# A change to a kernel

A Trainium2 kernel in raw Bass. Each change is traced through the code before it is run; then its result is given, and at the end why.

## The inputs

From the reference program:

~~~python
kernel_name = 'mk_gnn_resnorm_d4_gnn_r8_3c7a00'
~~~

The reference program's inputs, by name, type and shape:

~~~text
x: float32 [6250, 128]
src: int32 [100000]
dst: int32 [100000]
edge_attr_8: float32 [100000, 8]
edge_weight: float32 [100000]
L0_gnn_W1: float32 [128, 128]
L0_gnn_b1: float32 [128]
L0_gnn_W2: float32 [128, 128]
L0_gnn_b2: float32 [128]
L0_gnn_W3: float32 [128, 128]
L0_gnn_b3: float32 [128]
L0_gnn_Wl: float32 [128, 128]
L0_gnn_bl: float32 [128]
L1_gnn_W1_self: float32 [128, 128]
L1_gnn_W1_neigh: float32 [128, 128]
L1_gnn_b1: float32 [128]
L1_gnn_W2_self: float32 [128, 128]
L1_gnn_W2_neigh: float32 [128, 128]
L1_gnn_b2: float32 [128]
L2_gnn_enc_w1: float32 [128, 128]
L2_gnn_enc_b1: float32 [128]
L2_gnn_enc_w2: float32 [128, 128]
L2_gnn_enc_b2: float32 [128]
L2_gnn_conv_w: float32 [5, 128, 128]
L2_gnn_gru_wih: float32 [384, 128]
L2_gnn_gru_whh: float32 [384, 128]
L2_gnn_gru_bih: float32 [384]
L2_gnn_gru_bhh: float32 [384]
L2_gnn_dec_w1: float32 [128, 128]
L2_gnn_dec_b1: float32 [128]
L2_gnn_dec_w2: float32 [128, 128]
L2_gnn_dec_b2: float32 [128]
L3_gnn_W: float32 [128, 128]
L3_gnn_b: float32 [128]
~~~

## The kernel

This version passes the check below. Parts that the changes do not touch are left out, as marked.

~~~python
from collections import namedtuple
from contextlib import ExitStack, contextmanager
import concourse.bass as bass
from concourse import mybir
F32, BF16, F16 = mybir.dt.float32, mybir.dt.bfloat16, mybir.dt.float16
I32, U16 = mybir.dt.int32, mybir.dt.uint16
ALU, ACT, AX = mybir.AluOpType, mybir.ActivationFunctionType, mybir.AxisListType.X
ds = bass.ds
P = 128
D = 128
N = 6250
E = 100000
CHUNKS = -(-N // P)
NP = CHUNKS * P
TAIL = N - (CHUNKS - 1) * P
STEPS = 5
EPS = 1e-5
ARENA = 49000
TB = 16
B = P * TB
NB = -(-E // B)
TILES = NB * TB
EDGES = TILES * P
EQ_PAIR = (TB + 1) * P
EQ_FAR = TB * P
EQ_SLOT = EQ_FAR * (TB // 2 + 1)
DUMP = NP * NP
SPARE = 2 * P * TB
ZONES = 24
PER_BATCH = 16 * TB
HALF_UP = (CHUNKS + 1) // 2
KEY_BIT = 0x20000000
BANK = 512
UC = 4
UNITS = -(-CHUNKS // UC)
PAD = UNITS * UC
BLOCKS = UNITS
SWEEPS = ((0, 4, 0), (4, 3, 4), (7, 3, 0), (10, 3, 4))
SPLIT = len(SWEEPS) - 1
SLOT = 4 * BANK
LAP = 8
LAPS = (CHUNKS - 1) // LAP
USED0 = LAP
LN_SCALE = 1024.0
LN_BOUND = 11.5
WEIGHTS = ("W1", "W2", "W3T", "Wl", "W1s", "W1n", "W2s", "W2n", "E1T", "E2T", "D1T", "D2T", "L3W",
           "wihT0", "wihT1", "wihT2", "whhT0", "whhT1", "whhT2", "cT0", "cT1", "cT2", "cT3", "cT4")
ROWS = ("b1", "b2", "bl", "sb1", "sb2", "db2", "b4")
COLS = ("b3", "eb1", "eb2", "bi0", "bi1", "bi2", "bh0", "bh1", "bh2", "db1")
def block_width(b):
    return min(BANK, NP - b * BANK)
def walk(eng, lead, main, after):
    lead(0, 0)
    main(0, 0)
    with eng.Fori(0, (UNITS - 1) // 2) as i:
        for q in (1, 0):
            j = 2 * i + (2 - q)
            lead(j, q)
            after(2 * i + (1 - q), 1 - q)
            main(j, q)
    after(UNITS - 1, 0)
def nothing(j, q):
    pass
class Count:
    def __init__(self, eng, sem):
        self.eng, self.sem, self.n, self.over = eng, sem, 0, None
    def mark(self, ins):
        ins.then_inc(self.sem, 1)
        self.n += 1
    def value(self, back=0):
        n = self.n - back
        return n if self.over is None else self.over[0] * self.over[1] + n
    def wait(self, back=0):
        self.eng.wait_ge(self.sem, self.value(back))
    @contextmanager
    def loop(self, start, end, per):
        base = self.n
        with self.eng.Fori(start, end) as i:
            self.over, self.n = (i, per), base - start * per
            yield i
            assert self.n == base - start * per + per, (self.n, base, per)
        self.over, self.n = None, base + (end - start) * per
Programs = namedtuple("Programs", "sync scalar gpsimd vector tensor")
def carve(arena):
    at = [0]
    def take(parts, shape, dtype):
        size = 1
        for s in shape:
            size *= s
        words = -(-size * (2 if dtype in (BF16, F16, U16) else 4) // 32) * 8
        ap = arena[0:parts, at[0]:at[0] + words]
        at[0] += words
        assert at[0] <= arena.shape[1], at[0]
        if dtype != F32:
            ap = ap.bitcast(dtype)
        ap = ap[:, 0:size]
        if len(shape) > 1:
            names = "abcd"[:len(shape)]
            ap = ap.rearrange(f"p ({' '.join(names)}) -> p {' '.join(names)}",
                              **{n: s for n, s in zip(names, shape)})
        return ap
    return take, at
def build_adjacency(nc, io, sems, persist, take, at, psum, c_added):
    W_adj, C_adj, keys = (io[k] for k in ("W_adj", "C_adj", "keys"))
    idx, cnt, deg, ident, zero, wsum = (persist[k] for k in ("idx", "cnt", "deg", "ident", "zero", "wsum"))
# ... lines 106 to 108 left out
    psD = psum[:, 3, :]
    psZ, psN, psR = psum[0:NB, 4, 0:P], psum[0:NB, 5, 0:P], psum[0:SPLIT, 6, 0:NB]
    psF, psL = psum[0:1, 7, 0:NB], psum[0:1, 7, P:P + NB]
    Eq = take(P, [2, EQ_SLOT], BF16)
    end = at[0]
    at[0] -= EQ_SLOT // 2
    ends = take(P, [2, TILES], I32)
    w, rest = take(P, [TILES], F32), take(P, [TILES], F32)
    cell, tmp = (take(P, [TILES], I32) for _ in range(2))
    row_ends = take(P, [2, TILES], I32)
    row_key, row_tmp = take(P, [TILES], I32), take(P, [TILES], I32)
    dst_f = take(P, [TILES], F32)
    far, near_ = take(P, [NB], F32), take(P, [NB], F32)
    farthest, nearest, order = take(NB, [1], F32), take(NB, [1], F32), take(NB, [1], F32)
    reach, meets, meets2, landed_by = (take(1, [2, NB], F32) if i == 0 else take(1, [NB - 1], F32) for i in range(4))
    limits, needed = take(NB, [SPLIT], F32), take(NB, [SPLIT], F32)
    last_of = take(SPLIT, [1], F32)
    at[0] = end
    key, flip, spare = (take(P, [TILES], I32) for _ in range(3))
    spare0 = take(P, [2 * TB], I32)
    dlo, dhi = take(P, [TILES], BF16), take(P, [TILES], BF16)
    V = take(P, [TILES, 4], BF16)
    ones = take(P, [16], BF16)
    ramp, rampb = take(P, [P], F32), take(P, [P], BF16)
    pcol = take(P, [1], F32)
    upto = take(P, [P], BF16)
    krow = take(P, [2, B], F32)
    Et = take(P, [2, TB, P], BF16)
    ohl, ohh, ohv = take(P, [2, TB, P], BF16), take(P, [2, TB, CHUNKS], BF16), take(P, [2, TB, 4, CHUNKS], BF16)
    total, more = take(P, [2, TB], F32), take(P, [TB], F32)
    mask = take(P, [TB], I32)
    names = "rows_in edges_in ramps ident_set zero_set key_set keys_out far_set far_turned zones_set row_used " \
            "equal_set own_set batch_counted cell_set dve_step merged hot_set dump_zeroed x_pad_set needed_set needed_turned"
    s = {n: sems(n) for n in names.split()}
    row_in = [sems(f"row_in{i}") for i in range(2)]
    w_zeroed = [sems(f"w_zeroed{i}") for i in range(2)]
    c_zeroed = [sems(f"c_zeroed{i}") for i in range(2)]
    loaded = persist["loaded"]
    def row_start(j):
        return j * EQ_PAIR if j < TB // 2 else (TB - 1 - j) * EQ_PAIR + (j + 1) * P
    def block_of(j, i):
        at = row_start(j) + (i - j) * P
        return slice(at, at + P)
    def own_at(i):
        return i if i < TB // 2 else TB // 2 + TB - 1 - i
    def sync(sp):
        sp.wait_ge(s["zero_set"], 1)
        sp.wait_ge(s["keys_out"], 16)
        W_rows = W_adj[0:DUMP, :].rearrange("(c p k) o -> p c (k o)", p=P, k=NP)
        halves = ((0, HALF_UP), (HALF_UP, CHUNKS))
        C_rows = C_adj[0:DUMP, :].rearrange("(c p k) o -> p c (k o)", p=P, k=NP)
        z16 = zero.bitcast(F16)
        sp.dma_start(W_adj[DUMP:DUMP + SPARE, :].rearrange("(p c) o -> p (c o)", c=2 * TB),
                     zero[:, 0:2 * TB]).then_inc(s["dump_zeroed"], 16)
        sp.dma_start(C_adj[DUMP:DUMP + SPARE, :].rearrange("(p c) o -> p (c o)", c=2 * TB),
                     z16[:, 0:2 * TB]).then_inc(s["dump_zeroed"], 16)
        for z in range(BLOCKS):
            at_, width = z * BANK, block_width(z)
# ... lines 167 to 173 left out
        for u in range(2):
            sp.wait_ge(w_zeroed[u], 16 * BLOCKS)
            sp.wait_ge(c_zeroed[u], 16 * BLOCKS)
        sp.wait_ge(s["batch_counted"], 1)
        x, x_nm = io["x"], persist["x_nm"]
        sp.dma_start(x_nm[:, 0:CHUNKS - 1, :],
                     x[0:(CHUNKS - 1) * P, :].rearrange("(c p) f -> p c f", p=P)).then_inc(loaded, 16)
        sp.wait_ge(s["x_pad_set"], 1)
        sp.dma_start(x_nm[0:TAIL, CHUNKS - 1, :], x[(CHUNKS - 1) * P:, :]).then_inc(loaded, 16)
        sp.dma_start(persist["weights"], io["weights"].rearrange("w p f -> p w f")).then_inc(loaded, 16)
        sp.dma_start(persist["rows"], io["rows"].rearrange("r f -> (r f)").unsqueeze(0)
                     .to_broadcast([P, len(ROWS) * D]).rearrange("p (r f) -> p r f", f=D)).then_inc(loaded, 16)
        sp.dma_start(persist["cols"], io["cols"]).then_inc(loaded, 16)
    def scalar(act):
        for to, of in ((row_ends[:, 0, :], io["src"]), (row_ends[:, 1, :], io["dst"])):
            act.dma_start(to, of.rearrange("(p t) -> p t", t=TILES)).then_inc(s["rows_in"], 16)
        for to, of in ((ends[:, 1, :], io["dst_t"]), (ends[:, 0, :], io["src_t"]), (w, io["ew_t"])):
            act.dma_start(to, of).then_inc(s["edges_in"], 16)
        act.wait_ge(s["key_set"], 1)
        act.dma_start(keys.rearrange("(p t) -> p t", t=TILES), row_key).then_inc(s["keys_out"], 16)
        act.wait_ge(s["keys_out"], 16)
        rows = keys.rearrange("(b e) -> b e", e=B)
        for b in range(NB):
            if b >= 2:
                act.wait_ge(s["row_used"], b - 1)
            act.dma_start(krow[:, b % 2, :].bitcast(I32),
                          rows[b:b + 1, :].to_broadcast([P, B])).then_inc(row_in[b % 2], 16)
    def gpsimd(pool):
        for to, step in ((ramp, 0), (pcol, 1)):
            pool.iota(to, [[1, to.shape[1]]], base=0, channel_multiplier=step,
                      allow_small_or_imprecise_dtypes=True).then_inc(s["ramps"], 1)
        pool.iota(spare0, [[1, 2 * TB]], base=0, channel_multiplier=2 * TB).then_inc(s["ramps"], 1)
        pool.iota(rest, [[P, TILES]], base=0, channel_multiplier=1,
                  allow_small_or_imprecise_dtypes=True).then_inc(s["ramps"], 1)
        pool.memset(pool_tick, 0.0).then_inc(s["ramps"], 1)
        pool.iota(order, [[0, 1]], base=1, channel_multiplier=1,
                  allow_small_or_imprecise_dtypes=True).then_inc(s["ramps"], 1)
        pool.iota(landed_by, [[PER_BATCH, NB // 2], [0, 2]], base=0, channel_multiplier=0,
                  allow_small_or_imprecise_dtypes=True).then_inc(s["ramps"], 1)
        for k, (first, n, _) in enumerate(SWEEPS[:SPLIT]):
            pool.memset(limits[:, k:k + 1], float((first + n) * BANK)).then_inc(s["ramps"], 1)
        pool.wait_ge(s["ramps"], 7 + SPLIT)
        pool.memset(ident, 1.0).then_inc(s["ident_set"], 1)
        pool.wait_ge(s["ident_set"], 1)
        pool.affine_select(out=ident, in_=ident, compare_op=ALU.is_equal, fill=0.0, base=0,
                           pattern=[[-1, P]], channel_multiplier=1).then_inc(s["ident_set"], 1)
        pool.wait_ge(s["dump_zeroed"], 32)
        pool.wait_ge(s["zones_set"], 1)
        for b in range(NB):
            if b <= ZONES:
                zeroed = 16 * BLOCKS if b == ZONES else \
                    pool.value_load(zones[b:b + 1, 0:1], min_val=16, max_val=16 * BLOCKS)
                for u in range(2):
                    pool.wait_ge(w_zeroed[u], zeroed)
                    if b == ZONES:
                        pool.wait_ge(c_zeroed[u], zeroed)
                waited(pool, pool_tick, ticked, b + max(0, b - 3))
            pool.wait_ge(s["cell_set"], b + 1)
            batches_before(pool, w_added, flight, flight_set, pool_tick, ticked, b, min(b, ZONES) + 1)
            for j in range(TB):
                add_column(pool, W_adj, idx, wsum, b * TB + j).then_inc(w_added[b % 2], 16)
    def vector(dve):
        step = Count(dve, s["dve_step"])
        def link(ins):
            step.mark(ins)
            step.wait()
        dve.memset(zero, 0.0).then_inc(s["zero_set"], 1)
        dve.memset(persist["x_nm"][:, CHUNKS - 1:, :].rearrange("p a b -> p (a b)"), 0.0).then_inc(s["x_pad_set"], 1)
        def cells(to, of_src, of_dst, high, keep_high=None, keep_low=None):
            link(dve.tensor_scalar(to, of_src, float(CHUNKS), None, ALU.mult))
            link(dve.tensor_scalar(high, of_dst, 7, None, ALU.logical_shift_right))
            if keep_high is not None:
                dve.tensor_copy(keep_high, high)
            link(dve.tensor_tensor(to, to, high, ALU.add))
            link(dve.tensor_scalar(to, to, 7, None, ALU.logical_shift_left))
            link(dve.tensor_scalar(high, of_dst, P - 1, None, ALU.bitwise_and))
            if keep_low is not None:
                dve.tensor_copy(keep_low, high)
            link(dve.tensor_tensor(to, to, high, ALU.bitwise_or))
        dve.wait_ge(s["rows_in"], 32)
        cells(row_key, row_ends[:, 0, :], row_ends[:, 1, :], row_tmp)
        dve.tensor_scalar(row_key, row_key, KEY_BIT, None, ALU.bitwise_or).then_inc(s["key_set"], 1)
        dve.wait_ge(s["edges_in"], 48)
        link(dve.tensor_copy(dst_f, ends[:, 1, :]))
        dve.tensor_reduce(far, dst_f.rearrange("p (b j) -> p b j", j=TB), AX, ALU.max) \
            .then_inc(s["far_set"], 1)
        dve.tensor_reduce(near_, dst_f.rearrange("p (b j) -> p b j", j=TB), AX, ALU.min) \
            .then_inc(s["far_set"], 1)
        cells(cell, ends[:, 0, :], ends[:, 1, :], tmp, dhi, dlo)
        dve.tensor_scalar(key, cell, KEY_BIT, None, ALU.bitwise_or)
        dve.wait_ge(s["ramps"], 7 + SPLIT)
        dve.wait_ge(s["far_turned"], 2)
        dve.tensor_reduce(farthest, psZ, AX, ALU.max).then_inc(s["needed_set"], 1)
        link(dve.tensor_reduce(nearest, psN, AX, ALU.min))
        dve.tensor_scalar(needed, limits, nearest[:, 0:1], order[:, 0:1], ALU.is_gt, ALU.mult) \
            .then_inc(s["needed_set"], 1)
        link(dve.tensor_copy(zones, farthest))
        link(dve.tensor_scalar(zones, zones, 9, None, ALU.logical_shift_right))
        dve.tensor_scalar(zones, zones, 16.0, 16.0, ALU.mult, ALU.add).then_inc(s["zones_set"], 1)
        dve.wait_ge(s["ramps"], 7 + SPLIT)
        dve.tensor_scalar(V[:, :, 3], rest, E - 0.5, None, ALU.is_lt)
        link(dve.tensor_scalar(spare0, spare0, DUMP, None, ALU.bitwise_or))
        pairs = NB // 2
        dve.tensor_copy(spare[:, 0:2 * pairs * TB].bitcast(U16).rearrange("p (b j) -> p b j", j=4 * TB),
                        spare0.bitcast(U16).unsqueeze(1).to_broadcast([P, pairs, 4 * TB]))
        link(dve.tensor_copy(spare[:, 2 * pairs * TB:].bitcast(U16), spare0[:, 0:TB].bitcast(U16)))
        dve.tensor_tensor(flip, cell, spare, ALU.bitwise_xor)
        link(dve.tensor_copy(V[:, :, 0], w))
        link(dve.tensor_tensor(rest, w, V[:, :, 0], ALU.subtract))
        link(dve.tensor_copy(V[:, :, 1], rest))
# ... lines 284 to 288 left out
        keyf = key.bitcast(F32)
        dve.wait_ge(s["needed_turned"], 3)
        link(dve.tensor_copy(reach[:, 0, :], psF))
        link(dve.tensor_copy(reach[:, 1, :], psL))
# ... lines 293 to 302 left out
        link(dve.tensor_scalar(ready, ready, 1, None, ALU.logical_shift_right))
        dve.tensor_scalar(ready, ready, float(PER_BATCH), None, ALU.mult).then_inc(persist["ready_set"], 1)
        def compare(b, slot):
            dve.wait_ge(row_in[slot], 16 * (b // 2 + 1))
            if b >= 2:
                dve.wait_ge(s["batch_counted"], b - 1)
            for j in range(TB):
                at = row_start(j)
                ins = dve.tensor_scalar(Eq[:, slot, at:at + (TB - j) * P], krow[:, slot, j * P:],
                                        keyf[:, b * TB + j:b * TB + j + 1], None, ALU.is_equal, ALU.add,
                                        accum_out=total[:, slot, j:j + 1])
            ins.then_inc(s["row_used"], 1)
            dve.tensor_tensor(ohl[:, slot], rampb.unsqueeze(1).to_broadcast([P, TB, P]),
                              dlo[:, b * TB:(b + 1) * TB].unsqueeze(2).to_broadcast([P, TB, P]), ALU.is_equal)
            dve.tensor_tensor(ohh[:, slot], rampb[:, 0:CHUNKS].unsqueeze(1).to_broadcast([P, TB, CHUNKS]),
                              dhi[:, b * TB:(b + 1) * TB].unsqueeze(2).to_broadcast([P, TB, CHUNKS]),
                              ALU.is_equal).then_inc(s["hot_set"], 1)
            dve.wait_ge(s["row_used"], b + 1)
            half = TB // 2
            near = Eq[:, slot, 0:half * EQ_PAIR].rearrange("p (r f) -> p r f", f=EQ_PAIR)[:, :, 0:P]
            far = Eq[:, slot, EQ_FAR:EQ_FAR * (half + 1)].rearrange("p (r f) -> p r f", f=EQ_FAR)[:, :, 0:P]
            for first, own in ((0, near), (half, far)):
                dve.tensor_tensor(Et[:, slot, first:first + half, :], own,
                                  upto.unsqueeze(1).to_broadcast([P, half, P]), ALU.mult)
            dve.wait_ge(s["hot_set"], b + 1)
            dve.tensor_tensor(ohv[:, slot], ohh[:, slot].unsqueeze(2).to_broadcast([P, TB, 4, CHUNKS]),
                              V[:, b * TB:(b + 1) * TB, :].unsqueeze(3).to_broadcast([P, TB, 4, CHUNKS]),
                              ALU.mult).then_inc(s["equal_set"], 1)
        def merge(b, slot):
            dve.wait_ge(s["batch_counted"], b + 1)
            sums = psS[:, slot, 0:TB * 5].rearrange("p (i c) -> p i c", c=5)
            at = slice(b * TB, (b + 1) * TB)
            dve.tensor_reduce(wsum[:, at], sums[:, :, 0:3], AX, ALU.add)
            dve.tensor_copy(cnt[:, at], sums[:, :, 3])
            dve.scalar_tensor_tensor(out=more, in0=sums[:, :, 4], scalar=-1.0, in1=total[:, slot, :], op0=ALU.mult,
                                     op1=ALU.add).then_inc(s["merged"], 1)
            dve.wait_ge(s["merged"], 3 * b + 1)
            dve.tensor_scalar(mask, more, 0.0, -1.0, ALU.is_equal, ALU.mult).then_inc(s["merged"], 1)
            dve.wait_ge(s["merged"], 3 * b + 2)
            dve.tensor_tensor(mask, mask, flip[:, at], ALU.bitwise_and).then_inc(s["merged"], 1)
            dve.wait_ge(s["merged"], 3 * b + 3)
            dve.tensor_tensor(idx[:, at], mask, spare[:, at], ALU.bitwise_xor).then_inc(s["cell_set"], 1)
        compare(0, 0)
        for b in range(NB):
            if b + 1 < NB:
                compare(b + 1, (b + 1) % 2)
            merge(b, b % 2)
        parts = psD[:, 0:4 * CHUNKS].rearrange("p (c k) -> p c k", c=4)
        link(dve.tensor_copy(deg[:, 0:4, :], parts))
        link(dve.tensor_tensor(deg[:, 0, :], deg[:, 0, :], deg[:, 1, :], ALU.add))
        link(dve.tensor_tensor(deg[:, 0, :], deg[:, 0, :], deg[:, 2, :], ALU.add))
        dve.wait_ge(s["ramps"], 7 + SPLIT)
        dve.tensor_copy(ones, ones).then_inc(built, 1)
    def tensor(pe):
        pe.wait_ge(s["zero_set"], 1)
        pe.matmul(psD[:, 0:4 * CHUNKS], zero[:, 0:P], zero[:, 0:4 * CHUNKS], start=True, stop=False,
                  skip_group_check=True)
        pe.wait_ge(s["ident_set"], 2)
        pe.wait_ge(s["far_set"], 2)
        pe.transpose(psZ, far, ident).then_inc(s["far_turned"], 1)
        pe.transpose(psN, near_, ident).then_inc(s["far_turned"], 1)
        pe.wait_ge(s["needed_set"], 2)
        pe.transpose(psF, farthest, ident[0:NB, 0:NB]).then_inc(s["needed_turned"], 1)
        pe.transpose(psL, nearest, ident[0:NB, 0:NB]).then_inc(s["needed_turned"], 1)
        pe.transpose(psR, needed, ident[0:NB, 0:NB]).then_inc(s["needed_turned"], 1)
        def batch(b, slot):
            pe.wait_ge(s["equal_set"], b + 1)
            if not isinstance(b, int) or b >= 2:
                pe.wait_ge(s["cell_set"], b - 1)
            for i in range(TB):
                for j in range(i + 1):
                    pe.matmul(psS[:, slot, 5 * i:5 * i + 4], Eq[:, slot, block_of(j, i)],
                              V[:, ds(b * TB + j, 1), :].rearrange("p a c -> p (a c)"),
                              start=(i == 0 and j == 0), stop=False, skip_group_check=True)
                pe.matmul(psS[:, slot, 5 * i + 4:5 * i + 5], Et[:, slot, own_at(i), :], ones[:, 0:1],
                          start=False, stop=(i == TB - 1), skip_group_check=True)
            for j in range(TB):
                ins = pe.matmul(psD[:, 0:4 * CHUNKS], ohl[:, slot, j, :],
                                ohv[:, slot, j].rearrange("p c k -> p (c k)"),
                                start=False, stop=False, skip_group_check=True)
            ins.then_inc(s["batch_counted"], 1)
        batch(0, 0)
        batch(1, 1)
        batch(2, 0)
        with pe.Fori(1, NB // 2) as i:
            for u in range(2):
                batch(2 * i + 1 + u, 1 - u)
    return Programs(sync, scalar, gpsimd, vector, tensor)
def waited(pool, tick, ticked, n):
    if n:
        pool.wait_ge(ticked, n)
    pool.tensor_tensor(tick[:, 1:2], tick[:, 0:1], tick[:, 0:1], ALU.add).then_inc(ticked, 1)
def batches_before(pool, added, flight, flight_set, tick, ticked, b, ticks):
    if b >= 2:
        pool.wait_ge(added[b % 2], PER_BATCH * (b // 2))
    if b in (1, 2):
        pool.wait_ge(added[(b - 1) % 2], PER_BATCH)
    if b == 3:
        pool.wait_ge(flight_set, 1)
    if b >= 3:
        before = pool.value_load(flight[0:1, b - 1:b], min_val=PER_BATCH, max_val=PER_BATCH * (NB // 2 + 1))
        pool.wait_ge(added[(b - 1) % 2], before)
        waited(pool, tick, ticked, ticks + b - 3)
def add_column(pool, table, idx, values, t):
    return pool.indirect_dma_start(table, bass.IndirectOffsetOnAxis(idx[:, t:t + 1], 0), values[:, t:t + 1], None,
                                   compute_op=ALU.add)
def stage_list():
    stages = [("start", None, (True, None, True)), ("gcn", 0, (True, None, True)), ("gcn", 1, (True, None, True)),
              ("gcn", 2, (False, "ln", False)),
              ("sage", 0, (False, 0, False)),
              ("enc", 1, (False, 1, False))]
    stages += [("gru", n, (False, 1, False)) for n in range(STEPS - 1)]
    return stages + [("gru", STEPS - 1, None), ("decode", None, (False, "ln", True)), ("last", None, None)]
class Bases:
    def __init__(self):
        self.products = self.read = self.seconds = 1
        self.features = self.inputs = self.gates = self.norms = 0
        self.used, self.sweep, self.selfs, self.sum_dve, self.sum_act = USED0, 0, 0, 0, 0
    def advance(self, name, arg, feeds):
        has = lambda *names: UNITS if name in names else 0
        self.products += has("gcn", "sage", "enc", "gru", "decode", "last")
        self.seconds += has("sage", "enc", "decode") + (UNITS if (name, arg) in
                                                           [("gcn", 2)] + [("gru", n) for n in range(STEPS - 1)] else 0)
        self.features += UNITS if feeds else 0
        self.inputs += has("gcn", "sage", "enc", "last")
        self.gates += has("gru")
        self.norms += UNITS if (name, arg) in (("gcn", 2), ("enc", 1)) or name in ("decode", "last") else 0
        self.read += has("gcn", "sage", "enc", "gru", "last")
def run_layers(nc, io, sems, persist, take, at, psum, c_added):
    W_adj, C_adj = io["W_adj"], io["C_adj"]
    idx, cnt, deg, ready = (persist[k] for k in ("idx", "cnt", "deg", "ready"))
# ... lines 434 to 438 left out
    at[0] = top
# ... lines 440 to 442 left out
    at[0] = max(end, at[0])
# ... lines 444 to 446 left out
    at[0] = top
# ... lines 448 to 451 left out
    at[0] = top
# ... lines 453 to 468 left out
    dinv_w, dinv_c, rdeg, dmask = (take(P, [PAD], F32) for _ in range(4))
# ... lines 470 to 475 left out
    reach1_wide, abs_eb2, abs_sb1, ones = (unit_out[:, 1, i, :] for i in range(4))
# ... lines 477 to 488 left out
    def unit(ap, j):
        return ap[:, ds(j * BANK, BANK)]
    def nodes(ap, j):
        return ap[:, ds(j * UC, UC), :]
    def bank_nm(b):
        return psum[:, b, :].rearrange("p (c f) -> p c f", f=D)
    def gpsimd(pool):
        for b in range(NB):
            batches_before(pool, c_added, flight, flight_set, pool_tick, ticked, b, ZONES + 1 + NB - 3)
            for j in range(TB):
                add_column(pool, C_adj, idx, cnt, b * TB + j).then_inc(c_added[b % 2], 16)
        for k, (name, arg, feeds) in enumerate(stages):
            if name in ("enc", "decode"):
                before = units_before(stages, k)
                bias = {"enc": None, "decode": row["b4"]}[name]
                def keep(j, q):
                    pool.wait_ge(s["unit_set"], j + (before + 1))
                    if bias is None:
                        ins = pool.tensor_copy(nodes(x_nm, j), unit_out[:, q])
                    else:
                        ins = pool.tensor_tensor(nodes(x_nm, j), unit_out[:, q],
                                                 bias.unsqueeze(1).to_broadcast([P, UC, D]), ALU.add)
                    ins.then_inc(s["kept"], 1)
                walk(pool, nothing, keep, nothing)
# ... lines 513 to 516 left out
        for k, (_, _, feeds) in enumerate(stages):
# ... lines 518 to 529 left out
                def load(c, slot):
                    sp.dma_start(ring[:, slot, 0:width], table[ds(c * P, P), c0:c0 + width]) \
                        .then_inc(landed[slot], 16)
# ... lines 533 to 568 left out
            def wait_read(j, behind):
                if isinstance(j, int) and j < behind:
                    return
                if name == "decode":
                    pe.wait_ge(s["new_set"], j + (base_new + 1 - behind))
                else:
                    pe.wait_ge(s["products_read"], j + (base.read + 1 - behind))
# ... lines 576 to 610 left out
                def wait_second(behind):
                    if isinstance(j, int) and j < behind:
                        return
                    pe.wait_ge(s["seconds_read"], j + (base.seconds + 1 - behind))
# ... lines 615 to 654 left out
            def own_features(sweep):
                first, n, bank = SWEEPS[sweep]
                for c in range(first * UC, min((first + n) * UC, CHUNKS)):
                    to = psum[:, bank + c // UC - first, c % UC * P:c % UC * P + P]
                    for part in range(1 if wide else 2):
                        lhs = h_nm[:, c, :] if wide else h_parts[:, part, c * P:(c + 1) * P]
                        ins = pe.matmul(to, lhs, ident if wide else ident16, start=False, stop=False,
                                        skip_group_check=True)
                ins.then_inc(s["selfs_added"], 1)
# ... lines 664 to 675 left out
            def run(i, half, c0):
                for u in range(4):
                    c = c0 + u
                    need = (i * 2 + (half + (u == 3))) + (feat + 1)
                    chunk(c, 4 * half + u, 0, 16 * i + 16 * (laps + 1), False, need)
            def spell(c):
                if 0 <= c < CHUNKS:
                    slot, lap = (LAP, base.sweep) if c == 0 else ((c - 1) % LAP, laps + (c - 1) // LAP)
                    chunk(c, slot, 0, 16 * (lap + 1), c == 0, feat + c // UC + 1)
# ... lines 685 to 762 left out
    def scalar(act):
# ... lines 764 to 773 left out
        for k, (name, arg, feeds) in enumerate(stages):
# ... lines 775 to 782 left out
            def lead(j, q):
                if name in ("gcn", "sage", "enc", "last"):
                    if not isinstance(j, int) or j >= 2:
                        act.wait_ge(s["products"], j + (base.products - 1))
                    if name in ("sage", "enc"):
                        act.activation(own_in[:, q], unit(h_fm, j), ACT.Copy)
                    act.activation(sum_in[:, q], unit(sum_fm, j), ACT.Copy).then_inc(s["inputs_set"], 1)
                elif name == "gru":
                    act.wait_ge(s["probs_in"], 2 * j + (2 * base.gates + 1))
                    act.activation(gate_r, psum[:, 4, :], ACT.Sigmoid, bias=br).then_inc(s["gates_set"], 1)
                    act.wait_ge(s["probs_in"], 2 * j + (2 * base.gates + 2))
                    act.activation(gate_z, psum[:, 5, :], ACT.Sigmoid, bias=bz).then_inc(s["gates_set"], 1)
# ... lines 795 to 809 left out
            def root(j):
                act.wait_ge(s["var_set"], j + (base.norms + 1))
                act.activation(std, meanvar[:, :, 1], ACT.Sqrt, bias=eps).then_inc(s["std_set"], 1)
# ... lines 813 to 861 left out
            if feeds:
                if (name, arg) == ("gcn", 0):
                    for n, to in abs_w.items():
                        act.activation(to, wt[n], ACT.Abs).then_inc(s["abs_set"], 1)
                    act.activation(abs_eb1, col["eb1"], ACT.Abs).then_inc(s["abs_set"], 1)
                    act.activation(abs_eb2, col["eb2"].to_broadcast([P, D]), ACT.Abs).then_inc(s["abs_set"], 1)
                    act.activation(abs_sb1, row["sb1"], ACT.Abs).then_inc(s["abs_set"], 1)
                for sweep, (first, n, bank) in enumerate(SWEEPS):
# ... lines 870 to 880 left out
                    if not wide:
# ... lines 882 to 885 left out
                        for b in range(0, n, 2):
                            c0, width = (first + b) * BANK, block_width(first + b)
                            act.activation(sum_fm[:, c0:c0 + width], psum[:, bank + b, 0:width], ACT.Copy,
                                           scale=scale).then_inc(s["sum_act"], 1)
            base.advance(name, arg, feeds)
            act.activation(tick[:, 0:1], tick[:, 0:1], ACT.Copy).then_inc(s["act_stage"], 1)
    def vector(dve):
        step = Count(dve, s["dve_step"])
        base = Bases()
        def link(ins):
            step.mark(ins)
            step.wait()
        def spread(ap):
            return ap.unsqueeze(2).to_broadcast([P, UC, D])
        def along(r):
            return r.unsqueeze(1).to_broadcast([P, UC, D])
# ... lines 902 to 906 left out
        for t in (rdeg, dinv_w, dinv_c):
            dve.memset(t[:, CHUNKS:], 0.0)
        now = slice(0, CHUNKS)
        link(dve.tensor_scalar(rdeg[:, now], deg[:, 3, :], 1.0, None, ALU.max))
        link(dve.reciprocal(rdeg[:, now], rdeg[:, now]))
        dve.tensor_scalar(deg[:, 3, :], deg[:, 3, :], 1.0, None, ALU.add)
        link(dve.tensor_scalar(deg[:, 0, :], deg[:, 0, :], 1.0, None, ALU.add))
        dve.wait_ge(loaded, 80)
        dve.tensor_tensor(br, col["bi0"], col["bh0"], ALU.add)
        dve.tensor_tensor(bz, col["bi1"], col["bh1"], ALU.add)
        link(dve.tensor_scalar(dmask[:, now], deg[:, 0, :], 0.0, None, ALU.is_gt))
        link(dve.tensor_copy(ident16, ident))
        dve.tensor_scalar(dinv_w[:, now], deg[:, 0, :], 1e-34, None, ALU.max).then_inc(s["deg_set"], 1)
        dve.tensor_scalar(dinv_c[:, now], deg[:, 3, :], 1e-34, None, ALU.max).then_inc(s["deg_set"], 1)
        dve.wait_ge(s["deg_root"], 2)
        link(dve.reciprocal(dinv_c[:, now], dinv_c[:, now]))
        link(dve.reciprocal(dinv_w[:, now], dinv_w[:, now]))
# ... lines 924 to 927 left out
        for k, (name, arg, feeds) in enumerate(stages):
# ... lines 929 to 950 left out
            norm_at = [None]
            def two_parts(of, j, scale=LN_SCALE):
                hi, lo = (h_parts[:, p_, :].rearrange("p (c f) -> p c f", f=D)[:, ds(j * UC, UC), :]
                          for p_ in range(2))
                link(dve.tensor_scalar(hi, of, scale, None, ALU.mult))
                dve.scalar_tensor_tensor(out=lo, in0=of, scalar=scale, in1=hi, op0=ALU.mult,
                                         op1=ALU.subtract).then_inc(s["features_set"], 1)
                dve.wait_ge(s["features_set"], j + (base.features + 1))
            def out_free(j, seconds_of=True, kept_of=True):
                if isinstance(j, int) and j < 2:
                    return
                if seconds_of:
                    dve.wait_ge(s["seconds"], j + (base.seconds - 1))
                if kept_of:
                    dve.wait_ge(s["kept"], j + (kept - 1))
            def main(j, q):
                at_ = lambda c: ds(j * UC + c, 1)
                norm_at[0] = j + (base.norms + 1)
                if name == "start":
                    dve.tensor_tensor(nodes(h_nm, j), nodes(x_nm, j), spread(dinv_w[:, ds(j * UC, UC)]),
                                      ALU.mult).then_inc(s["features_set"], 1)
                elif name == "gcn" and arg < 2:
                    dve.wait_ge(s["products"], j + (base.products + 1))
# ... lines 974 to 1129 left out
NEXT_GRU = {("enc", 1): 0} | {("gru", n): n + 1 for n in range(STEPS - 1)}
def units_before(stages, k):
    return UNITS * sum((n, a) == ("gcn", 2) or n in ("sage", "enc", "gru", "decode") for n, a, _ in stages[:k])
def new_before(stages, k):
    return 1 + UNITS * sum(n in ("gru", "decode") for n, _, _ in stages[:k])
def hi_before(stages, k):
    return UNITS * sum(n in ("enc", "decode") or (n == "gru" and f is not None) for n, _, f in stages[:k])
def marks_per_unit(name, arg, feeds):
    if name == "gcn":
        return 3 if arg == 2 else 0
    return {"start": 0, "sage": 2, "enc": 3, "last": 2,
            "gru": 3 if feeds else 4, "decode": 5}[name]
def gnn_kernel(nc, io):
    with ExitStack() as ctx:
        arena = ctx.enter_context(nc.sbuf_tensor("arena", [P, ARENA], F32))
        psum = ctx.enter_context(nc.psum_tensor("psum", [P, 8, BANK], F32))
        def sems(name):
            return ctx.enter_context(nc.semaphore(name))
        take, at = carve(arena)
        persist = dict(idx=take(P, [TILES], I32), cnt=take(P, [TILES], F16), deg=take(P, [4, CHUNKS], F32),
                       ident=take(P, [P], F32), weights=take(P, [len(WEIGHTS), D], F32),
                       rows=take(P, [len(ROWS), D], F32), cols=take(P, [len(COLS)], F32), loaded=sems("loaded"))
        start = at[0]
        persist["x_nm"] = take(P, [PAD, D], F32)
        at[0] = start
        persist["zero"] = take(P, [BANK], F32)
        at[0] = start + PAD * D
# ... lines 1157 to 1164 left out
        at[0] = top
# ... lines 1166 to 1169 left out
            def _(sp):
                build.sync(sp)
                layers.sync(sp)
            @block.scalar
            def _(act):
                build.scalar(act)
                layers.scalar(act)
            @block.gpsimd
            def _(pool):
                build.gpsimd(pool)
                layers.gpsimd(pool)
            @block.vector
            def _(dve):
                build.vector(dve)
                layers.vector(dve)
            @block.tensor
            def _(pe):
                build.tensor(pe)
                layers.tensor(pe)
def kernel(**inputs):
# ... lines 1190 to 1192 left out
    a = {k: np.ascontiguousarray(v) for k, v in inputs.items()}
    def padded(v, fill):
        v = np.concatenate([v, np.full(EDGES - E, fill, v.dtype)]).reshape(NB, B)
        return v[[b // 4 * 4 + (1, 3, 0, 2)[b % 4] if b < NB - 1 else b for b in range(NB)]].reshape(EDGES)
    def by_tile(v):
        return np.ascontiguousarray(v.reshape(TILES, P).T)
    wih, whh = a["L2_gnn_gru_wih"].reshape(3, D, D), a["L2_gnn_gru_whh"].reshape(3, D, D)
# ... lines 1200 to 1206 left out
        named[f"cT{i}"] = a["L2_gnn_conv_w"][i].T
    bih, bhh = a["L2_gnn_gru_bih"].reshape(3, D), a["L2_gnn_gru_bhh"].reshape(3, D)
    arrays = {
        "x": a["x"], "src": padded(a["src"], N - 1), "dst": padded(a["dst"], N - 1),
        "src_t": by_tile(padded(a["src"], N - 1)), "dst_t": by_tile(padded(a["dst"], N - 1)),
        "ew_t": by_tile(padded(a["edge_weight"], 0)),
        "weights": np.stack([named[n] for n in WEIGHTS]),
        "rows": np.stack([a["L0_gnn_b1"], a["L0_gnn_b2"], a["L0_gnn_bl"], a["L1_gnn_b1"], a["L1_gnn_b2"],
# ... lines 1215 to 1219 left out
    io = {n: nc.dram_tensor(f"in_{n}", v.shape, mybir.dt.from_np(v.dtype), kind="ExternalInput").ap()
          for n, v in arrays.items()}
    io["out"] = nc.dram_tensor("out", (N, D), F32, kind="ExternalOutput").ap()
    io["W_adj"] = nc.dram_tensor("W_adj", (DUMP + SPARE, 1), F32, kind="Internal").ap()
    io["C_adj"] = nc.dram_tensor("C_adj", (DUMP + SPARE, 1), F16, kind="Internal").ap()
    io["keys"] = nc.dram_tensor("keys", (EDGES,), I32, kind="Internal").ap()
# ... lines 1226 to 1229 left out
~~~

## The check

Each version is built for the chip and then run in the instruction-level simulator with its race detector on. The run must end, and the outputs must be finite and agree with the reference within bounds. A version can fail by a data race, a semaphore race, a deadlock, NaN or inf, wrong values, a read of memory that it has not written, or a refusal by the build. The simulator fills memory that was never written with NaN and refuses most reads of bytes that still belong to an earlier tile.

## Change 1, to the kernel above

~~~diff
--- before.py
+++ after.py
@@ -15,7 +15,7 @@
 TAIL = N - (CHUNKS - 1) * P
 STEPS = 5
 EPS = 1e-5
-ARENA = 49000
+ARENA = 49088
 TB = 16
 B = P * TB
 NB = -(-E // B)
@@ -29,7 +29,8 @@
 ZONES = 24
 PER_BATCH = 16 * TB
 HALF_UP = (CHUNKS + 1) // 2
-KEY_BIT = 0x20000000
+KEY_BIT = 0x50000000
+DVE_ROWS = TB // 2
 BANK = 512
 UC = 4
 UNITS = -(-CHUNKS // UC)
@@ -113,7 +114,7 @@
     end = at[0]
     at[0] -= EQ_SLOT // 2
     ends = take(P, [2, TILES], I32)
-    w, rest = take(P, [TILES], F32), take(P, [TILES], F32)
+    rest = take(P, [TILES], F32)
     cell, tmp = (take(P, [TILES], I32) for _ in range(2))
     row_ends = take(P, [2, TILES], I32)
     row_key, row_tmp = take(P, [TILES], I32), take(P, [TILES], I32)
@@ -124,21 +125,23 @@
     limits, needed = take(NB, [SPLIT], F32), take(NB, [SPLIT], F32)
     last_of = take(SPLIT, [1], F32)
     at[0] = end
-    key, flip, spare = (take(P, [TILES], I32) for _ in range(3))
+    key, flip = (take(P, [TILES], I32) for _ in range(2))
     spare0 = take(P, [2 * TB], I32)
     dlo, dhi = take(P, [TILES], BF16), take(P, [TILES], BF16)
     V = take(P, [TILES, 4], BF16)
-    ones = take(P, [16], BF16)
+    ones, one = take(P, [16], BF16), take(P, [8], F32)
     ramp, rampb = take(P, [P], F32), take(P, [P], BF16)
     pcol = take(P, [1], F32)
     upto = take(P, [P], BF16)
     krow = take(P, [2, B], F32)
     Et = take(P, [2, TB, P], BF16)
-    ohl, ohh, ohv = take(P, [2, TB, P], BF16), take(P, [2, TB, CHUNKS], BF16), take(P, [2, TB, 4, CHUNKS], BF16)
+    ohl, ohv = take(P, [TB, P], F32), take(P, [2, TB, 2, CHUNKS], F32)
+    w = take(P, [TILES], F32)
     total, more = take(P, [2, TB], F32), take(P, [TB], F32)
+    apart = take(P, [2, (TB - DVE_ROWS) * P], BF16)
     mask = take(P, [TB], I32)
-    names = "rows_in edges_in ramps ident_set zero_set key_set keys_out far_set far_turned zones_set row_used " \
-            "equal_set own_set batch_counted cell_set dve_step merged hot_set dump_zeroed x_pad_set needed_set needed_turned"
+    names = "rows_in edges_in key_used ramps ident_set zero_set key_set keys_out far_set far_turned zones_set row_used " \
+            "equal_set own_set apart_set late_rows batch_counted cell_set dve_step merged hot_set dump_zeroed x_pad_set needed_set needed_turned"
     s = {n: sems(n) for n in names.split()}
     row_in = [sems(f"row_in{i}") for i in range(2)]
     w_zeroed = [sems(f"w_zeroed{i}") for i in range(2)]
@@ -193,11 +196,41 @@
         act.dma_start(keys.rearrange("(p t) -> p t", t=TILES), row_key).then_inc(s["keys_out"], 16)
         act.wait_ge(s["keys_out"], 16)
         rows = keys.rearrange("(b e) -> b e", e=B)
-        for b in range(NB):
-            if b >= 2:
-                act.wait_ge(s["row_used"], b - 1)
+        def load_keys(b):
             act.dma_start(krow[:, b % 2, :].bitcast(I32),
                           rows[b:b + 1, :].to_broadcast([P, B])).then_inc(row_in[b % 2], 16)
+        load_keys(0)
+        load_keys(1)
+        keyf = key.bitcast(F32)
+        act.wait_ge(s["key_used"], 1)
+        late = TB - DVE_ROWS
+        def distance(b, u):
+            j, slot = DVE_ROWS + u, b % 2
+            n = b * late + u
+            if n >= 2:
+                act.wait_ge(s["late_rows"], n - 1)
+            act.activation(apart[:, u % 2, 0:(TB - j) * P], krow[:, slot, j * P:], ACT.Square,
+                           bias=keyf[:, b * TB + j:b * TB + j + 1], scale=-1.0).then_inc(s["apart_set"], 1)
+        def equality(b, u):
+            j, slot = DVE_ROWS + u, b % 2
+            at = row_start(j)
+            act.wait_ge(s["apart_set"], b * late + u + 1)
+            act.activation(Eq[:, slot, at:at + (TB - j) * P], apart[:, u % 2, 0:(TB - j) * P], ACT.Relu,
+                           bias=one[:, 0:1], scale=-1.0,
+                           accum_out=total[:, slot, j:j + 1]).then_inc(s["late_rows"], 1)
+        for b in range(NB):
+            act.wait_ge(row_in[b % 2], 16 * (b // 2 + 1))
+            if b >= 2:
+                act.wait_ge(s["batch_counted"], b - 1)
+            distance(b, 0)
+            for u in range(late):
+                if u + 1 < late:
+                    distance(b, u + 1)
+                equality(b, u)
+            if b + 2 < NB:
+                act.wait_ge(s["row_used"], b + 1)
+                act.wait_ge(s["late_rows"], (b + 1) * late)
+                load_keys(b + 2)
     def gpsimd(pool):
         for to, step in ((ramp, 0), (pcol, 1)):
             pool.iota(to, [[1, to.shape[1]]], base=0, channel_multiplier=step,
@@ -260,7 +293,8 @@
         dve.tensor_reduce(near_, dst_f.rearrange("p (b j) -> p b j", j=TB), AX, ALU.min) \
             .then_inc(s["far_set"], 1)
         cells(cell, ends[:, 0, :], ends[:, 1, :], tmp, dhi, dlo)
-        dve.tensor_scalar(key, cell, KEY_BIT, None, ALU.bitwise_or)
+        dve.memset(one, 1.0)
+        dve.tensor_scalar(key, cell, KEY_BIT, None, ALU.bitwise_or).then_inc(s["key_used"], 1)
         dve.wait_ge(s["ramps"], 7 + SPLIT)
         dve.wait_ge(s["far_turned"], 2)
         dve.tensor_reduce(farthest, psZ, AX, ALU.max).then_inc(s["needed_set"], 1)
@@ -274,10 +308,10 @@
         dve.tensor_scalar(V[:, :, 3], rest, E - 0.5, None, ALU.is_lt)
         link(dve.tensor_scalar(spare0, spare0, DUMP, None, ALU.bitwise_or))
         pairs = NB // 2
-        dve.tensor_copy(spare[:, 0:2 * pairs * TB].bitcast(U16).rearrange("p (b j) -> p b j", j=4 * TB),
-                        spare0.bitcast(U16).unsqueeze(1).to_broadcast([P, pairs, 4 * TB]))
-        link(dve.tensor_copy(spare[:, 2 * pairs * TB:].bitcast(U16), spare0[:, 0:TB].bitcast(U16)))
-        dve.tensor_tensor(flip, cell, spare, ALU.bitwise_xor)
+        dve.tensor_tensor(flip[:, 0:2 * pairs * TB].rearrange("p (b j) -> p b j", j=2 * TB),
+                          cell[:, 0:2 * pairs * TB].rearrange("p (b j) -> p b j", j=2 * TB),
+                          spare0.unsqueeze(1).to_broadcast([P, pairs, 2 * TB]), ALU.bitwise_xor)
+        dve.tensor_tensor(flip[:, 2 * pairs * TB:], cell[:, 2 * pairs * TB:], spare0[:, 0:TB], ALU.bitwise_xor)
         link(dve.tensor_copy(V[:, :, 0], w))
         link(dve.tensor_tensor(rest, w, V[:, :, 0], ALU.subtract))
         link(dve.tensor_copy(V[:, :, 1], rest))
@@ -306,27 +340,30 @@
             dve.wait_ge(row_in[slot], 16 * (b // 2 + 1))
             if b >= 2:
                 dve.wait_ge(s["batch_counted"], b - 1)
-            for j in range(TB):
+            for j in range(DVE_ROWS):
                 at = row_start(j)
                 ins = dve.tensor_scalar(Eq[:, slot, at:at + (TB - j) * P], krow[:, slot, j * P:],
                                         keyf[:, b * TB + j:b * TB + j + 1], None, ALU.is_equal, ALU.add,
                                         accum_out=total[:, slot, j:j + 1])
             ins.then_inc(s["row_used"], 1)
-            dve.tensor_tensor(ohl[:, slot], rampb.unsqueeze(1).to_broadcast([P, TB, P]),
-                              dlo[:, b * TB:(b + 1) * TB].unsqueeze(2).to_broadcast([P, TB, P]), ALU.is_equal)
-            dve.tensor_tensor(ohh[:, slot], rampb[:, 0:CHUNKS].unsqueeze(1).to_broadcast([P, TB, CHUNKS]),
+            high, weighted = ohv[:, slot, :, 1, :], ohv[:, slot, :, 0, :]
+            dve.tensor_tensor(high, rampb[:, 0:CHUNKS].unsqueeze(1).to_broadcast([P, TB, CHUNKS]),
                               dhi[:, b * TB:(b + 1) * TB].unsqueeze(2).to_broadcast([P, TB, CHUNKS]),
                               ALU.is_equal).then_inc(s["hot_set"], 1)
+            if b >= 1:
+                dve.wait_ge(s["batch_counted"], b)
+            dve.tensor_tensor(ohl, rampb.unsqueeze(1).to_broadcast([P, TB, P]),
+                              dlo[:, b * TB:(b + 1) * TB].unsqueeze(2).to_broadcast([P, TB, P]), ALU.is_equal)
             dve.wait_ge(s["row_used"], b + 1)
             half = TB // 2
             near = Eq[:, slot, 0:half * EQ_PAIR].rearrange("p (r f) -> p r f", f=EQ_PAIR)[:, :, 0:P]
             far = Eq[:, slot, EQ_FAR:EQ_FAR * (half + 1)].rearrange("p (r f) -> p r f", f=EQ_FAR)[:, :, 0:P]
-            for first, own in ((0, near), (half, far)):
-                dve.tensor_tensor(Et[:, slot, first:first + half, :], own,
-                                  upto.unsqueeze(1).to_broadcast([P, half, P]), ALU.mult)
+            dve.tensor_tensor(Et[:, slot, 0:half, :], near, upto.unsqueeze(1).to_broadcast([P, half, P]), ALU.mult)
             dve.wait_ge(s["hot_set"], b + 1)
-            dve.tensor_tensor(ohv[:, slot], ohh[:, slot].unsqueeze(2).to_broadcast([P, TB, 4, CHUNKS]),
-                              V[:, b * TB:(b + 1) * TB, :].unsqueeze(3).to_broadcast([P, TB, 4, CHUNKS]),
+            dve.tensor_tensor(weighted, high, w[:, b * TB:(b + 1) * TB].unsqueeze(2).to_broadcast([P, TB, CHUNKS]),
+                              ALU.mult)
+            dve.wait_ge(s["late_rows"], (b + 1) * (TB - DVE_ROWS))
+            dve.tensor_tensor(Et[:, slot, half:, :], far, upto.unsqueeze(1).to_broadcast([P, half, P]),
                               ALU.mult).then_inc(s["equal_set"], 1)
         def merge(b, slot):
             dve.wait_ge(s["batch_counted"], b + 1)
@@ -341,21 +378,18 @@
             dve.wait_ge(s["merged"], 3 * b + 2)
             dve.tensor_tensor(mask, mask, flip[:, at], ALU.bitwise_and).then_inc(s["merged"], 1)
             dve.wait_ge(s["merged"], 3 * b + 3)
-            dve.tensor_tensor(idx[:, at], mask, spare[:, at], ALU.bitwise_xor).then_inc(s["cell_set"], 1)
+            dve.tensor_tensor(idx[:, at], mask, spare0[:, b % 2 * TB:(b % 2 + 1) * TB], ALU.bitwise_xor).then_inc(s["cell_set"], 1)
         compare(0, 0)
         for b in range(NB):
             if b + 1 < NB:
                 compare(b + 1, (b + 1) % 2)
             merge(b, b % 2)
-        parts = psD[:, 0:4 * CHUNKS].rearrange("p (c k) -> p c k", c=4)
-        link(dve.tensor_copy(deg[:, 0:4, :], parts))
-        link(dve.tensor_tensor(deg[:, 0, :], deg[:, 0, :], deg[:, 1, :], ALU.add))
-        link(dve.tensor_tensor(deg[:, 0, :], deg[:, 0, :], deg[:, 2, :], ALU.add))
+        link(dve.tensor_copy(deg, psD[:, 0:2 * CHUNKS].rearrange("p (c k) -> p c k", c=2)))
         dve.wait_ge(s["ramps"], 7 + SPLIT)
         dve.tensor_copy(ones, ones).then_inc(built, 1)
     def tensor(pe):
         pe.wait_ge(s["zero_set"], 1)
-        pe.matmul(psD[:, 0:4 * CHUNKS], zero[:, 0:P], zero[:, 0:4 * CHUNKS], start=True, stop=False,
+        pe.matmul(psD[:, 0:2 * CHUNKS], zero[:, 0:P], zero[:, 0:2 * CHUNKS], start=True, stop=False,
                   skip_group_check=True)
         pe.wait_ge(s["ident_set"], 2)
         pe.wait_ge(s["far_set"], 2)
@@ -367,6 +401,7 @@
         pe.transpose(psR, needed, ident[0:NB, 0:NB]).then_inc(s["needed_turned"], 1)
         def batch(b, slot):
             pe.wait_ge(s["equal_set"], b + 1)
+            pe.wait_ge(s["late_rows"], b * (TB - DVE_ROWS) + (TB - DVE_ROWS))
             if not isinstance(b, int) or b >= 2:
                 pe.wait_ge(s["cell_set"], b - 1)
             for i in range(TB):
@@ -377,7 +412,7 @@
                 pe.matmul(psS[:, slot, 5 * i + 4:5 * i + 5], Et[:, slot, own_at(i), :], ones[:, 0:1],
                           start=False, stop=(i == TB - 1), skip_group_check=True)
             for j in range(TB):
-                ins = pe.matmul(psD[:, 0:4 * CHUNKS], ohl[:, slot, j, :],
+                ins = pe.matmul(psD[:, 0:2 * CHUNKS], ohl[:, j, :],
                                 ohv[:, slot, j].rearrange("p c k -> p (c k)"),
                                 start=False, stop=False, skip_group_check=True)
             ins.then_inc(s["batch_counted"], 1)
@@ -907,9 +942,9 @@
         for t in (rdeg, dinv_w, dinv_c):
             dve.memset(t[:, CHUNKS:], 0.0)
         now = slice(0, CHUNKS)
-        link(dve.tensor_scalar(rdeg[:, now], deg[:, 3, :], 1.0, None, ALU.max))
+        link(dve.tensor_scalar(rdeg[:, now], deg[:, 1, :], 1.0, None, ALU.max))
         link(dve.reciprocal(rdeg[:, now], rdeg[:, now]))
-        dve.tensor_scalar(deg[:, 3, :], deg[:, 3, :], 1.0, None, ALU.add)
+        dve.tensor_scalar(deg[:, 1, :], deg[:, 1, :], 1.0, None, ALU.add)
         link(dve.tensor_scalar(deg[:, 0, :], deg[:, 0, :], 1.0, None, ALU.add))
         dve.wait_ge(loaded, 80)
         dve.tensor_tensor(br, col["bi0"], col["bh0"], ALU.add)
@@ -917,7 +952,7 @@
         link(dve.tensor_scalar(dmask[:, now], deg[:, 0, :], 0.0, None, ALU.is_gt))
         link(dve.tensor_copy(ident16, ident))
         dve.tensor_scalar(dinv_w[:, now], deg[:, 0, :], 1e-34, None, ALU.max).then_inc(s["deg_set"], 1)
-        dve.tensor_scalar(dinv_c[:, now], deg[:, 3, :], 1e-34, None, ALU.max).then_inc(s["deg_set"], 1)
+        dve.tensor_scalar(dinv_c[:, now], deg[:, 1, :], 1e-34, None, ALU.max).then_inc(s["deg_set"], 1)
         dve.wait_ge(s["deg_root"], 2)
         link(dve.reciprocal(dinv_c[:, now], dinv_c[:, now]))
         link(dve.reciprocal(dinv_w[:, now], dinv_w[:, now]))
@@ -1146,7 +1181,7 @@
         def sems(name):
             return ctx.enter_context(nc.semaphore(name))
         take, at = carve(arena)
-        persist = dict(idx=take(P, [TILES], I32), cnt=take(P, [TILES], F16), deg=take(P, [4, CHUNKS], F32),
+        persist = dict(idx=take(P, [TILES], I32), cnt=take(P, [TILES], F16), deg=take(P, [2, CHUNKS], F32),
                        ident=take(P, [P], F32), weights=take(P, [len(WEIGHTS), D], F32),
                        rows=take(P, [len(ROWS), D], F32), cols=take(P, [len(COLS)], F32), loaded=sems("loaded"))
         start = at[0]
@@ -1207,8 +1242,8 @@
         named[f"cT{i}"] = a["L2_gnn_conv_w"][i].T
     bih, bhh = a["L2_gnn_gru_bih"].reshape(3, D), a["L2_gnn_gru_bhh"].reshape(3, D)
     arrays = {
-        "x": a["x"], "src": padded(a["src"], N - 1), "dst": padded(a["dst"], N - 1),
-        "src_t": by_tile(padded(a["src"], N - 1)), "dst_t": by_tile(padded(a["dst"], N - 1)),
+        "x": a["x"], "src": padded(a["src"], N - 1), "dst": padded(a["dst"], NP - 1),
+        "src_t": by_tile(padded(a["src"], N - 1)), "dst_t": by_tile(padded(a["dst"], NP - 1)),
         "ew_t": by_tile(padded(a["edge_weight"], 0)),
         "weights": np.stack([named[n] for n in WEIGHTS]),
         "rows": np.stack([a["L0_gnn_b1"], a["L0_gnn_b2"], a["L0_gnn_bl"], a["L1_gnn_b1"], a["L1_gnn_b2"],
~~~

### Trace

1. The hunks in order.
- `ARENA` 49000 → 49088 words.
- `KEY_BIT` 0x20000000 → 0x50000000; `DVE_ROWS` = 8.
- `w` leaves the region overlaid on `Eq`; `spare` and `ohh` go; `one`, `apart` are new; `ohl` becomes one F32 slot `[TB, P]`; `ohv` becomes F32 `[2, TB, 2, CHUNKS]`; semaphores `key_used`, `apart_set`, `late_rows`.
- ScalarE computes rows 8..15 of `Eq` and `total` by Square then Relu, and reloads `krow`.
- VectorE: `memset(one)`, and `key` increments `key_used`.
- `flip` is formed from `spare0` directly.
- `compare`: 8 rows, `high`, `ohl`, `weighted`, `Et` in two halves with a wait on `late_rows`.
- `merge` reads `spare0`; `deg` has 2 planes; `psD` is 98 columns wide.
- TensorE waits on `late_rows`, and uses `ohl[:, j, :]`.
- Layers read `deg[:, 1, :]`; padded `dst` is `NP - 1`.

2. Constants: CHUNKS = 49, NP = 6272, NB = 49, TILES = 784, EQ_PAIR = 2176, EQ_FAR = 2048, EQ_SLOT = 18432, late = 8.

3. Overlay. `at[0] -= EQ_SLOT // 2` steps back 9216 words, which is slot 1 of `Eq`. The region holds `ends`, `rest`, `cell`, `tmp`, `row_ends`, `row_key`, `row_tmp`, `dst_f`, `far`, `near_`, `farthest`, `nearest`, `order`, `reach`, `meets`, `meets2`, `landed_by`, `limits`, `needed`, `last_of`. Before the change only VectorE wrote `Eq` slot 1, in `compare(1, 1)`, after its preamble. Now ScalarE writes it as well. Is ScalarE's first slot-1 write ordered after VectorE's preamble?

4. ScalarE's waits up to that write:
- `key_set` ≥ 1, `keys_out` ≥ 16, `key_used` ≥ 1.
- b = 0: `row_in[0]` ≥ 16, then `apart_set` and `late_rows`, which ScalarE increments itself.
- End of b = 0, since 2 < 49: `act.wait_ge(s["row_used"], b + 1)`, so `row_used` ≥ 1.
- b = 1: `row_in[1]` ≥ 16, then `equality(1, 0)` writes slot 1.

`row_used` reaches 1 on the last `tensor_scalar` of `compare(0, 0)`, which follows the whole preamble on VectorE's FIFO queue, with `link` waits in between. The last preamble readers of the overlay (`flip` from `cell`, the `rest` chain, `reach`, `ready`) are followed by `link` waits or precede that increment. TensorE's reads of `far`, `farthest` and `needed` are covered by VectorE's waits on `far_turned` and `needed_turned` ≥ 3. The `row_key` DMA is covered by `keys_out`. ScalarE's b = 0 writes go to slot 0, outside the overlay. The `row_used` wait closes this. Lines 284–288 and 293–302 are left out.

5. `one`: the memset has no increment, but the next VectorE instruction carries `key_used`, and ScalarE waits on it before any Relu. `one` lies after `end`, so it aliases nothing in this stage.

6. `apart`. For n = 8b + u, `distance` writes slot u % 2 after `late_rows` ≥ n − 1, meaning equality n − 2, the last reader of that slot, is complete. n = 2 waits 1; n = 8 waits 7 (equality 6, slot 0); n = 391 waits 390. `equality` n waits `apart_set` ≥ n + 1. The order d0, d1, e0, d2, e1 never waits on a later instruction. The widest row is (16 − 8)·128 = 1024, which fits.

7. Values. The largest cell is below 6272² ≈ 39.3M < 2^26, so the bits do not meet 0x50000000. The exponent field is 160 + (0..4), so keys lie between 2^33 and 2^38 and one ulp is at least 2^10. A nonzero difference squares to at least 2^20; the largest square is about 2^76, finite in bf16. Relu(1 − d²) gives 1 or 0. The accumulator sums 0/1 values in fp32. The Trainium skill ("ScalarE: Activation LUTs") allows a per-partition pointer bias, and `total` is F32.

8. `krow` reload. `load_keys(b + 2)` follows `row_used` ≥ b + 1 (VectorE's reads) and `late_rows` ≥ 8(b + 1), whose equalities each waited on their `distance`. One DMA is in flight per `row_in` slot.

9. `Eq` and `total` reuse at batch b, same slot as b − 2. ScalarE waits `batch_counted` ≥ b − 1, so TensorE's reads of `Eq` for b − 2 are done. TensorE waited on `equal_set` ≥ b − 1, so the `Et` far read of b − 2 is done too. But `total[:, slot, :]` is read by `merge(b − 2)`, in `scalar_tensor_tensor(out=more, ..., in1=total[:, slot, :])`. Is that read ordered before `accum_out=total[:, slot, j:j + 1]` of `equality(b, 0)`?

10. Take b = 2. VectorE runs `compare(0)`, `compare(1)`, `merge(0)`, `compare(2)`. `merge(0)` starts on `batch_counted` ≥ 1 and reads `total[:, 0, 0:16]`. ScalarE, before `equality(2, 0)` writes `total[:, 0, 8]`, has waited on:
- `row_used` ≥ 1 (end of b = 0) and ≥ 2 (end of b = 1);
- `late_rows` ≥ 16, `apart_set` ≥ 17, `row_in[0]` ≥ 32;
- `batch_counted` ≥ 1.

`row_used` = 2 comes from the eight rows at the start of `compare(1)`, before `merge(0)`. `batch_counted` = 1 comes from TensorE's `batch(0)`, which waited only on `equal_set` ≥ 1 and `late_rows` ≥ 8; the `cell_set` wait starts at b ≥ 2. Neither implies `merge(0)`. ScalarE never waits on `merged` or `cell_set`. `row_in[0]` ≥ 32 comes from a DMA that ScalarE issued after `row_used` ≥ 1. Nothing orders the read of `total[:, 0, 8:16]` in `merge(0)` against the ScalarE write for batch 2. Before the change both accesses were on VectorE, `merge(0)` ahead of `compare(2)`.

11. Timing at that point: `merge(0)` also sits behind the tail of `compare(1)`, including `late_rows` ≥ 16, the very event after which ScalarE enters batch 2. VectorE then runs the `Et` far product, a reduce and a copy before the read, while ScalarE runs two Squares and a Relu. The two overlap closely. The same gap stands for a middle batch: b = 20 knows `batch_counted` ≥ 19 (batch 18, which waited `cell_set` ≥ 17, `merge(16)`) and `row_used` ≥ 20 (`compare(19)`, after `merge(17)`), but needs `merge(18)`. The last batch, 48, lacks `merge(46)` likewise.

12. `ohl` single slot: `compare(b)` waits `batch_counted` ≥ b; TensorE `batch(b − 1)` needs `equal_set` ≥ b from `compare(b − 1)`, `late_rows` ≥ 8b and `cell_set` ≥ b − 2, all earlier. ScalarE batch b needs `batch_counted` ≥ b − 1 and its `row_used` wait comes after its increments. No cycle forms. `weighted` follows `hot_set` ≥ b + 1; the increment of `equal_set` is on the last instruction.

13. Far blocks: `row_start(15)` = 2048, `row_start(8)` = 7·2176 + 1152 = 16384 = 8·2048, inside `far`, read after `late_rows` ≥ 8(b + 1).

14. Space in words: `w` +784, `spare` −784, `one` +8, `ohl` 2048 both ways, `ohh` −784, `ohv` 3136 both ways, `apart` +1024, `deg` 200 → 104. The net is +152 against an `ARENA` growth of 88; the starting total cannot be formed, as lines 1157–1164 are left out. 49088·4 = 196352 bytes fits the partition.

15. The rest. The degree matmul has both operands F32 and 98 columns in bank 3. `flip` covers 768 + 16 tiles, and batch 48 uses `spare0[:, 0:TB]` in both places. Padded edges now count into node 6271, beyond N, with `dhi` = 48, `dlo` = 127; `zones` gives 6271 >> 9 = 12, so 208 = 16·BLOCKS, within `max_val`.

16. Weighing. The unordered pair in step 10 is missing on every schedule and is met at batch 2 of the adjacency build. The arena assertion in step 14 is only possible and cannot be shown from the printed lines. Wrong values would follow only from the race. The forecast is a data race on `total` between `merge(0)` on VectorE and `equality(2, 0)` on ScalarE.

Verdict before the run: it fails with a data race (chance of passing: 7 in 100).

### Result

The version failed with a data race.

~~~text
RaceCondition: Single-core race (core 0)
WRITE(arena) without proper synchronization with prior op READ(arena) which is DVE instruction #83, but this WRITE is only synchronized with DVE instructions through #75.
Prior Instruction I-16472 : DVE TensorScalarPtr out=[dt.float32@arena_set+47952:[[49088, 128], [1, 16]]] in=[dt.float32@psum_set+4:[[4096, 128], [5, 16]], -1, dt.float32@arena_set+47920:[[49088, 128], [1, 16]]] op0=AluOpType.mult reverse0=False op1=AluOpType.add reverse1=False apply_transpose=False is_tensor_scalar_addr=False is_scalar_tensor_tensor=True is_tensor_tensor_scan=False negate_second_output=False  update:S[merged]++1
Current Instruction I-5635 : ACT Activation wait:S[apart_set]>=17 out=[dt.bfloat16@arena_set+42672:[[98176, 128], [1, 1024]], dt.float32@arena_set+47928:[[49088, 128], [1, 1]]] in=[dt.bfloat16@arena_set+95936:[[98176, 128], [1, 1024]], dt.float32@arena_set+35536:[[49088, 128], [1, 1]], -1, 0] func=ActivationFunctionType.Relu  update:S[late_rows]++1
~~~

## Trying a fix

Step 10 found it. The read, DVE #83 (`S[merged]++1`), covers 16 words of `total` at 47920. The ACT Relu (`apart_set` >= 17) is `equality(2, 0)`, writing 47928, `total[:, 0, 8]`. ScalarE is synchronized only through DVE #75. ScalarE must wait for `merged` from `merge(b - 2)`.

~~~diff
--- before.py
+++ after.py
@@ -223,4 +223,5 @@
             if b >= 2:
                 act.wait_ge(s["batch_counted"], b - 1)
+                act.wait_ge(s["merged"], 3 * b - 5)
             distance(b, 0)
             for u in range(late):
~~~

The read in `merge(b - 2)` raises `merged` to 3(b − 2) + 1 = 3b − 5, so it completes before any ScalarE write of batch b. That merge needs only `late_rows` up to 8b and `batch_counted` ≥ b − 1, both free of ScalarE's batch b, so no cycle forms. Later `merged` increments follow VectorE's own waits on the earlier ones. The space total is unchanged. The remaining risk is a second fault after batch 2, in left-out lines or in the values. Chance of passing: 86 in 100.

The patched version passed the check.

The pass confirms that the one wait on `merged` orders the reuse of `total` and exposes no second fault; the patched version was not run on a chip. It cures the fault. It gives up the overlap of `distance(b, 0)` and `distance(b, 1)` with `merge(b - 2)`: a wait before `equality(b, 0)` would also do. "That merge needs only" is false: `compare(b - 1)` also waits for `row_in`, whose load ScalarE issues in batch b − 3 or earlier.

## Why change 1 failed

The rule comes from the Trainium skill ("Trainium Architecture — The Big Picture"): engines are ordered only through semaphores, so a write must wait for another engine's earlier read. In the original kernel VectorE wrote all of `total`, and `dve.wait_ge(s["merged"], 3 * b + 1)` stood between the read and `compare(b + 2)`.

A chip is exposed too: an early write would put batch 2's count into `more`, which can make `mask` and `idx` wrong (not run).

The trace in hindsight. Steps 9 and 10 decided it, and they hold.

The space doubt of step 14 is settled: the build accepted the kernel. By the message's addresses, `apart` starts at bf16 offset 95936, word 47968; adding 1024 words and `mask`'s 16 gives 49008, under 49088. The patched version adds none.

Step 4 rested partly on left-out preamble lines, and step 5 on VectorE's queue order for `one`; the patched version leaves both untouched, which settles them for the simulator only. The trace named no second fault, and the run showed none.

To carry over. When a change moves part of a slotted buffer's writes to another engine, list every reader of each output, `accum_out` included, and check that the new writer waits, directly or through another engine's wait, on a semaphore raised by the slot's previous read or by a later compute instruction of its engine.
